# Reordering of the tensor and scalar engines' work inside the attention pipeline loop

A Trainium2 kernel in raw Bass, reviewed for correctness before it was run.

## The reference

~~~python
import numpy as np
import jax
import jax.numpy as jnp
def _softmax(x, axis=-1):
    return jax.nn.softmax(x, axis=axis)
def _gelu(x):
    return jax.nn.gelu(x, approximate=True)
def _silu(x):
    return jax.nn.silu(x)
def _sigmoid(x):
    return jax.nn.sigmoid(x)
def _layernorm(x, axis=-1, eps=1e-05):
    m = jnp.mean(x, axis=axis, keepdims=True)
    v = jnp.var(x, axis=axis, keepdims=True)
    return (x - m) / jnp.sqrt(v + eps)
def _scatter_add(tgt, idx, src, axis=0):
    return tgt.at[idx].add(src)
def _segment_sum(src, seg, n):
    return jax.ops.segment_sum(src, seg, n)
kernel_name = 'mk_audio_tower_d1_tok_audfeat768_r4_e4d5e6'
def setup_inputs(seed: int=0):
    np.random.seed(seed)
    _w = jnp.asarray
    def _rec_inputs():
        import jax
        import jax.numpy as jnp
        _rk = jax.random.key(seed)
        x = -4.65018e-05 + 0.999886 * jax.random.normal(jax.random.fold_in(_rk, 1), (128, 256, 192), jnp.float32)
        return x
    x = _rec_inputs()
    def _L0_tok_setup():
        import jax, jax.numpy as jnp
        import numpy as np
        key = jax.random.key(seed)
        ks = jax.random.split(key, 8)
        B, S, TD, DM = (16, 1024, 192, 192)
        s = 0.02
        return {'text_embeddings': jax.random.normal(ks[0], (B, S, TD), jnp.float32), 'W_w': jax.random.normal(ks[1], (DM, TD), jnp.float32) * s, 'W_b': jax.random.normal(ks[2], (DM,), jnp.float32) * s, 'b': jnp.zeros((DM,), jnp.float32), 'V_w': jax.random.normal(ks[3], (1, DM), jnp.float32) * s, 'V_b': jax.random.normal(ks[4], (1,), jnp.float32) * s, 'P_w': jax.random.normal(ks[5], (DM, TD), jnp.float32) * s, 'P_b': jax.random.normal(ks[6], (DM,), jnp.float32) * s, 'patch_len': 4, 'stride': 2}
    _L0_tok_all = _L0_tok_setup()
    _L0_tok_in = {k: v for k, v in _L0_tok_all.items() if k in ('W_w', 'W_b', 'b', 'V_w', 'V_b', 'P_w', 'P_b')}
    del _L0_tok_all
    def _L0_attn_setup():
        import jax, jax.numpy as jnp
        import numpy as np
        NUM_HEADS = 8
        def _attn(q, k, v, scale):
            a = jax.nn.softmax(jnp.einsum('bhqd,bhkd->bhqk', q, k) * scale, axis=-1)
            return jnp.einsum('bhqk,bhkd->bhqd', a, v)
        key = jax.random.key(seed)
        k1, k2, k3 = jax.random.split(key, 3)
        B, N, C = (8, 256, 192)
        x = jax.random.normal(k1, (B, N, C), dtype=jnp.float32)
        w_qkv = jax.random.normal(k2, (3 * C, C), dtype=jnp.float32) * 0.02
        w_proj = jax.random.normal(k3, (C, C), dtype=jnp.float32) * 0.02
        b_proj = jnp.zeros((C,), dtype=jnp.float32)
        return {'x': x, 'w_qkv': w_qkv, 'w_proj': w_proj, 'b_proj': b_proj}
    _L0_attn_all = _L0_attn_setup()
    _L0_attn_in = {k: v for k, v in _L0_attn_all.items() if k in ('w_qkv', 'w_proj', 'b_proj')}
    del _L0_attn_all
    def _L0_ffn_setup():
        import jax, jax.numpy as jnp
        import numpy as np
        DIM = 192
        HIDDEN = 192
        NUM_EXPERTS = 4
        B, S = (16, 512)
        key = jax.random.key(seed)
        ks = jax.random.split(key, 7)
        sd = 1.0 / np.sqrt(DIM)
        sh = 1.0 / np.sqrt(HIDDEN)
        return {'x': jax.random.normal(ks[0], (B, S, DIM), dtype=jnp.float32), 'router_w': jax.random.uniform(ks[1], (DIM, NUM_EXPERTS), jnp.float32, -sd, sd), 'router_b': jax.random.uniform(ks[2], (NUM_EXPERTS,), jnp.float32, -sd, sd), 'w1': jax.random.uniform(ks[3], (NUM_EXPERTS, DIM, HIDDEN), jnp.float32, -sd, sd), 'b1': jax.random.uniform(ks[4], (NUM_EXPERTS, HIDDEN), jnp.float32, -sd, sd), 'w2': jax.random.uniform(ks[5], (NUM_EXPERTS, HIDDEN, DIM), jnp.float32, -sd, sd), 'b2': jax.random.uniform(ks[6], (NUM_EXPERTS, DIM), jnp.float32, -sd, sd)}
    _L0_ffn_all = _L0_ffn_setup()
    _L0_ffn_in = {k: v for k, v in _L0_ffn_all.items() if k in ('router_w', 'router_b', 'w1', 'b1', 'w2', 'b2')}
    del _L0_ffn_all
    return {'x': x, 'L0_tok_W_w': _L0_tok_in['W_w'], 'L0_tok_W_b': _L0_tok_in['W_b'], 'L0_tok_b': _L0_tok_in['b'], 'L0_tok_V_w': _L0_tok_in['V_w'], 'L0_tok_V_b': _L0_tok_in['V_b'], 'L0_tok_P_w': _L0_tok_in['P_w'], 'L0_tok_P_b': _L0_tok_in['P_b'], 'L0_attn_w_qkv': _L0_attn_in['w_qkv'], 'L0_attn_w_proj': _L0_attn_in['w_proj'], 'L0_attn_b_proj': _L0_attn_in['b_proj'], 'L0_ffn_router_w': _L0_ffn_in['router_w'], 'L0_ffn_router_b': _L0_ffn_in['router_b'], 'L0_ffn_w1': _L0_ffn_in['w1'], 'L0_ffn_b1': _L0_ffn_in['b1'], 'L0_ffn_w2': _L0_ffn_in['w2'], 'L0_ffn_b2': _L0_ffn_in['b2']}
def reference(x, L0_tok_W_w, L0_tok_W_b, L0_tok_b, L0_tok_V_w, L0_tok_V_b, L0_tok_P_w, L0_tok_P_b, L0_attn_w_qkv, L0_attn_w_proj, L0_attn_b_proj, L0_ffn_router_w, L0_ffn_router_b, L0_ffn_w1, L0_ffn_b1, L0_ffn_w2, L0_ffn_b2):
    import jax
    import jax.numpy as jnp
    def _L0_tok_ref(text_embeddings, W_w, W_b, b, V_w, V_b, P_w, P_b, patch_len, stride):
        import jax, jax.numpy as jnp
        import numpy as np
        B, S, TD = text_embeddings.shape
        A = jnp.tanh(jnp.einsum('bst,dt->bsd', text_embeddings, W_w) + W_b + b)
        scores = jnp.einsum('bsd,od->bso', A, V_w)[..., 0] + V_b[0]
        starts = jnp.arange(0, S - patch_len + 1, stride)
        idx = starts[:, None] + jnp.arange(patch_len)
        sw = scores[:, idx]
        w = jax.nn.softmax(sw, axis=-1)
        xw = text_embeddings[:, idx]
        attended = jnp.einsum('bpl,bplt->bpt', w, xw)
        return jnp.einsum('bpt,dt->bpd', attended, P_w) + P_b
    def _L0_attn_ref(x, w_qkv, w_proj, b_proj):
        import jax, jax.numpy as jnp
        import numpy as np
        NUM_HEADS = 8
        def _attn(q, k, v, scale):
            a = jax.nn.softmax(jnp.einsum('bhqd,bhkd->bhqk', q, k) * scale, axis=-1)
            return jnp.einsum('bhqk,bhkd->bhqd', a, v)
        B, N, C = x.shape
        H = NUM_HEADS
        hd = C // H
        g = hd // 3
        scale = hd ** (-0.5)
        qkv = (x @ w_qkv.T).reshape(B, N, 3, H, hd).transpose(2, 0, 3, 1, 4)
        q, k, v = (qkv[0], qkv[1], qkv[2])
        q3, q4, q5 = (q[..., :g], q[..., g:2 * g], q[..., 2 * g:])
        k3, k4, k5 = (k[..., :g], k[..., g:2 * g], k[..., 2 * g:])
        v3, v4, v5 = (v[..., :g], v[..., g:2 * g], v[..., 2 * g:])
        def merge(o):
            return o.transpose(0, 2, 1, 3).reshape(B, N, C // 3)
        x3 = merge(_attn(q4, jnp.concatenate([k3, k4], axis=2), jnp.concatenate([v3, v4], axis=2), scale))
        x4 = merge(_attn(q5, jnp.concatenate([k3, k5], axis=2), jnp.concatenate([v3, v5], axis=2), scale))
        x5 = merge(_attn(q5, jnp.concatenate([k4, k5], axis=2), jnp.concatenate([v4, v5], axis=2), scale))
        out = jnp.concatenate([x3, x4, x5], axis=2)
        return out @ w_proj.T + b_proj
    def _L0_ffn_ref(x, router_w, router_b, w1, b1, w2, b2):
        import jax, jax.numpy as jnp
        import numpy as np
        DIM = 192
        HIDDEN = 192
        NUM_EXPERTS = 4
        B, S = (16, 512)
        logits = jnp.einsum('bsd,de->bse', x, router_w) + router_b
        probs = jax.nn.softmax(logits, axis=-1)
        idx = jnp.argmax(probs, axis=-1)
        dispatch = jax.nn.one_hot(idx, NUM_EXPERTS, dtype=x.dtype)
        h = jnp.einsum('bsd,edh->besh', x, w1) + b1[None, :, None, :]
        h = jax.nn.gelu(h, approximate=False)
        y = jnp.einsum('besh,ehd->besd', h, w2) + b2[None, :, None, :]
        out = jnp.einsum('besd,bse->bsd', y, dispatch)
        out = out + x
        return out
    h = _L0_tok_ref(x, L0_tok_W_w, L0_tok_W_b, L0_tok_b, L0_tok_V_w, L0_tok_V_b, L0_tok_P_w, L0_tok_P_b, 4, 2)
    h = h + _L0_attn_ref(_layernorm(h, axis=-1), L0_attn_w_qkv, L0_attn_w_proj, L0_attn_b_proj)
    h = h + _L0_ffn_ref(_layernorm(h, axis=-1), L0_ffn_router_w, L0_ffn_router_b, L0_ffn_w1, L0_ffn_b1, L0_ffn_w2, L0_ffn_b2)
    return h
_drawn_inputs = setup_inputs
def setup_inputs(seed=0):
    import zlib
    import numpy as np
    out = dict(_drawn_inputs(seed))
    spreads = {'L0_tok_b': (0.0, 2.0), 'L0_attn_b_proj': (0.0, 0.1)}
    factors = {'L0_tok_W_b': 43.384, 'L0_ffn_b1': 4.532}
    for name, (base, spread) in spreads.items():
        noise = np.random.default_rng([zlib.crc32(name.encode()), seed]).standard_normal(out[name].shape)
        drawn = base * np.exp(spread * noise) if base else spread * noise
        out[name] = jnp.asarray(drawn.astype(out[name].dtype))
    for name, factor in factors.items():
        out[name] = (out[name] * factor).astype(out[name].dtype)
    return out
~~~

## The kernel before

This version passed the check below.

Parts that the change does not touch are left out, as marked.

~~~python
import numpy as np
import concourse.bass as bass
from concourse import mybir
from contextlib import ExitStack
F32 = mybir.dt.float32
F16 = mybir.dt.float16
BF16 = mybir.dt.bfloat16
ALU = mybir.AluOpType
ACT = mybir.ActivationFunctionType
AX = mybir.AxisListType
C = 192
CA, CB = 128, 64
NT = 128
NP = 127
NS = 112
S = 256
HEADS, GRP, QUAD = 8, 2, 4
G8 = C // HEADS // 3
SCALE = float(C // HEADS) ** -0.5
EPS = 1e-5
NE = 4
HID = 192
HCH = NE * HID // 128
FAR = 2.0 ** 15
G = 4
SPLITS = (("wqkv", 512), ("wproj", C), ("wrouter", NE), ("w1", NE * HID))
# ... lines 27 to 32 left out
def setup(nc, t, dram):
    with ExitStack() as ctx:
        sb = lambda name, shape, dt: ctx.enter_context(nc.sbuf_tensor(name, shape, dt))
        sem = lambda name: ctx.enter_context(nc.semaphore(name))
# ... lines 37 to 121 left out
def tokenize(nc, t, dram, NB):
    NG = NB // G
    with ExitStack() as ctx:
        sb = lambda name, shape, dt=F32: ctx.enter_context(nc.sbuf_tensor(name, shape, dt))
        ps = lambda name, shape, dt=F32: ctx.enter_context(nc.psum_tensor(name, shape, dt))
        sem = lambda name: ctx.enter_context(nc.semaphore(name))
# ... lines 128 to 337 left out
def norm_terms(nc, t, NB, name):
    with ExitStack() as ctx:
        sb = lambda n, shape: ctx.enter_context(nc.sbuf_tensor(name + n, shape, F32))
        step, var_made, root_made = (ctx.enter_context(nc.semaphore(name + n)) for n in ("step", "var_made", "root_made"))
# ... lines 342 to 371 left out
            nc.scalar.activation(root[:, :], var[:, :], ACT.Sqrt).then_inc(root_made, 1)
def attend(nc, t, NB):
    with ExitStack() as ctx:
        sb = lambda name, shape, dt=F32: ctx.enter_context(nc.sbuf_tensor(name, shape, dt))
        ps = lambda name, shape, dt=F32: ctx.enter_context(nc.psum_tensor(name, shape, dt))
        sem = lambda name: ctx.enter_context(nc.semaphore(name))
        U = 4
        NQ, NK = 3 * HEADS, 3 * HEADS
        K0 = NQ * 32
        scaled, moved = sb("scaled", [128, C]), sb("moved", [128, 1])
        hn = sb("hn", [128, C])
        hx = sb("hx", [128, 2, 2 * C], F16)
        ay = sb("ay", [128, 2 * C], F16)
        att = sb("att", [128, C])
        xt = sb("xt", [128, 3, 128], F16)
        yt = sb("yt", [128, 3, 128], F16)
        raw = sb("raw", [128, 5 * HEADS, G8])
        qk = sb("qk", [128, 2, K0 + NK * 32], F16)
        vn = sb("vn", [128, U, 3 * HEADS * 32])
        kt = sb("kt", [128, U, 3, GRP, 128], F16)
        qt = sb("qt", [128, 2, 2, GRP, 128], F16)
        qm = sb("qm", [128, 2, 3, GRP, 128], F16)
        top = sb("tops", [128, 2, QUAD, 10])
        probs = sb("probs", [128, 2, HEADS, 768])
        ot = sb("ot", [128, 3, 128])
        inv = sb("att_inv", [128, 3, HEADS])
        one = sb("one", [128, 1])
        ones16 = sb("ones16", [128, 128], F16)
        p_ma = ps("p_maxa", [128, 8, 128])
        p_mb = ps("p_maxb", [128, 4, 128])
        p_s = [ps("p_s0", [128, 4, 128]), ps("p_s1", [128, 4, 128])]
        p_s5 = ps("p_s5", [128, 4, 128])
        p_o = ps("p_o", [128, 4, 128])
        p_z = ps("p_z", [128, 512])
        def slots(ring, first, n):
            return qk[:, ring, first:first + n * 32].rearrange("p (s d) -> p s d", d=32)
        consts, zeros, sp_ready = sem("consts"), sem("zeros"), sem("sp_ready")
        pool_scaled, pool_xhi, pool_x = sem("pool_scaled"), sem("pool_xhi"), sem("pool_x")
        pool_yhi, pool_y = sem("pool_yhi"), sem("pool_y")
        pool_khigh, pool_k, pool_qhigh, pool_q, pool_q5 = (sem(n) for n in ("pool_khigh", "pool_k", "pool_qhigh", "pool_q", "pool_q5"))
        dma_x, dma_k, dma_q, dma_y, dma_qm = (sem(n) for n in ("dma_x", "dma_k", "dma_q", "dma_y", "dma_qm"))
        pe_qkv, act_qk, act_v = sem("pe_qkv"), sem("act_qk"), sem("act_v")
        pe_fc = [sem(f"pe_fc{u}") for u in range(4)]
        pe_ma = [sem(f"pe_ma{u}") for u in range(4)]
        pe_mb = [sem(f"pe_mb{u}") for u in range(4)]
        dve_ma = [sem(f"dve_ma{u}") for u in range(4)]
        dve_mb = [sem(f"dve_mb{u}") for u in range(4)]
        dve_min = sem("dve_min")
        pe_half = [sem(f"pe_half{u}") for u in range(4)]
        pe_s1 = [sem(f"pe_s1{u}") for u in range(4)]
        pe_s0 = [sem(f"pe_s0{u}") for u in range(4)]
        act_e5, act_e1, act_e0 = ([sem(f"act_e{n}{u}") for u in range(4)] for n in (5, 1, 0))
        pe_pv = sem("pe_pv")
        act_ot, pe_on, dve_inv, dve_att = sem("act_ot"), sem("pe_on"), sem("dve_inv"), sem("dve_att")
        pe_proj, dve_h = sem("pe_proj"), sem("dve_h")
        block = ctx.enter_context(nc.Block())
        def loop(eng, body):
            for i in range(-4, 3):
                body(i, i % U)
            rounds = (NB - 7) // U
            with eng.Fori(0, rounds) as j:
                for r in range(U):
                    body(j * U + (3 + r), (3 + r) % U)
            for i in range(3 + U * rounds, NB + 3):
                body(i, i % U)
        @block.sync
        def _(sp):
            def ready(signal, count):
                sp.wait_ge(signal, count)
                sp.sem_inc(sp_ready, 1)
            def body(i, r):
                if within(i + 3, NB):
                    ready(pool_x, seen(i + 4))
                    if within(i + 2, NB):
                        ready(pe_qkv, seen(i + 3))
                    sp.dma_start_transpose(xt[:, :, :], hx[:, (r + 1) % 2, :]).then_inc(dma_x, 16)
                if within(i + 2, NB):
                    ready(pool_k, seen(i + 3))
                    if within(i - 2, NB):
                        ready(pe_s0[3], seen(i - 1))
                    sp.dma_start_transpose(kt[:, (r + 2) % U].rearrange("p k g n -> p (k g) n"), qk[:, r % 2, K0:K0 + 768]).then_inc(dma_k, 16)
                    ready(pool_q, seen(i + 3))
                    if within(i, NB):
                        ready(pe_ma[1], seen(i + 1))
                        ready(pe_mb[1], seen(i + 1))
                    sp.dma_start_transpose(qt[:, r % 2].rearrange("p k g n -> p (k g) n"), qk[:, r % 2, 0:512]).then_inc(dma_q, 16)
                if within(i - 2, NB):
                    ready(pool_y, seen(i - 1))
                    if within(i - 3, NB):
                        ready(pe_proj, seen(i - 2))
                    sp.dma_start_transpose(yt[:, :, :], ay[:, :]).then_inc(dma_y, 16)
                if within(i + 1, NB):
                    ready(dve_min, seen(i + 2))
                    ready(pool_q5, seen(i + 2))
                    if within(i - 1, NB):
                        ready(pe_s0[3], seen(i))
                    sp.dma_start_transpose(qm[:, (r + 1) % 2].rearrange("p v g n -> p (v g) n"), qk[:, (r + 1) % 2, 0:768]).then_inc(dma_qm, 16)
            loop(sp, body)
        def z_reader(i, use):
            while not isinstance(i, int) or i >= -4:
                i, use = (i, 0) if use else (i - 1, 1)
                if use == 0 and within(i + 3, NB):
                    return act_v, i + 4
                if use == 1 and within(i - 2, NB):
                    return dve_h, i - 1
            return consts, 0
        @block.tensor
        def _(pe):
            pe.wait_ge(consts, 3)
            full = lambda j: slice(32 * j, 32 * j + 32)
            short = lambda j: slice(32 * j, 32 * j + 24)
            def products(i, r, u):
                g, lo = u // 2, 2 * (u % 2)
                ahead, gm = (1, 1) if u < 2 else (2, 0)
                bm, rk, rq = i + ahead, (r + ahead) % U, (r + ahead) % 2
                a, b, c, d = lo, lo + 1, 2 - lo, 3 - lo
                has_s, has_m = within(i, NB), within(bm, NB)
                def score(o, j, kind, versions):
                    return nc.tensor.matmul(o, kt[full(j), r, kind, g, :], qm[full(j), r % 2, versions, g, :],
                                            start=True, stop=True, skip_group_check=True)
                def maximum(o, j, kind, cols):
                    return nc.tensor.matmul(o, qt[short(j), rq, kind, gm, :], kt[short(j), rk, cols, gm, :],
                                            start=True, stop=True, skip_group_check=True)
                if has_s:
                    if u == 0:
                        pe.wait_ge(dma_qm, seen(16 * (i + 1)))
                    pe.wait_ge(act_e1[u - 1] if u else act_e1[3], seen(i + 1 if u else i))
                    score(p_s[1][:, 0:2, :], b, 0, slice(0, 2))
                if has_m:
                    if u == 2:
                        pe.wait_ge(dma_k, seen(16 * (bm + 1)))
                        pe.wait_ge(dma_q, seen(16 * (bm + 1)))
                    pe.wait_ge(dve_ma[u - 1], seen(i + 2 if u < 3 else i + 3))
                    maximum(p_ma[:, 4:5, :], c, 1, slice(2, 3)).then_inc(pe_fc[u], 1)
                if has_s:
                    pe.wait_ge(act_e5[u - 1] if u else act_e5[3], seen(i + 1 if u else i))
                    score(p_s5[:, 0:2, :], a, 2, slice(1, 3)).then_inc(pe_half[u], 1)
                if has_m:
                    maximum(p_ma[:, 0:2, :], d, 0, slice(0, 2))
                if has_s:
                    score(p_s[1][:, 2:4, :], b, 1, slice(0, 3, 2)).then_inc(pe_s1[u], 1)
                if has_m:
                    maximum(p_ma[:, 2:4, :], d, 1, slice(0, 2))
                    pe.wait_ge(pe_fc[u], seen(bm + 1))
                    maximum(p_ma[:, 5:6, :], d, 1, slice(2, 3)).then_inc(pe_ma[u], 1)
                    pe.wait_ge(dve_mb[u - 1], seen(i + 2 if u < 3 else i + 3))
                    maximum(p_mb[:, 0:2, :], c, 0, slice(0, 2))
                if has_s:
                    pe.wait_ge(act_e0[u - 1] if u else act_e0[3], seen(i + 1 if u else i))
                    score(p_s[0][:, 0:2, :], a, 0, slice(0, 2))
                if has_m:
                    maximum(p_mb[:, 2:4, :], c, 1, slice(0, 2)).then_inc(pe_mb[u], 1)
                if has_s:
                    pe.wait_ge(pe_half[u], seen(2 * i + 1))
                    score(p_s5[:, 2:4, :], b, 2, slice(1, 3)).then_inc(pe_half[u], 1)
                    score(p_s[0][:, 2:4, :], a, 1, slice(0, 3, 2)).then_inc(pe_s0[u], 1)
            def rows(o, x, name, bias=None):
                wa, wl, wb, wbl = t.split[name]
                nc.tensor.matmul(o, x[:, 0, :], wa[:, :], start=True, stop=False)
                nc.tensor.matmul(o, x[:, 0, :], wl[:, :], start=False, stop=False)
                nc.tensor.matmul(o, x[:, 1, :], wb[:, :], start=False, stop=False)
                nc.tensor.matmul(o, x[:, 1, :], wbl[:, :], start=False, stop=False)
                if bias is not None:
                    nc.tensor.matmul(o, ones16[:, :], bias[:, :], start=False, stop=False)
                return nc.tensor.matmul(o, x[:, 2, :], t.third[name][:, :], start=False, stop=True)
            def qkv(i):
                if within(i + 3, NB):
                    pe.wait_ge(dma_x, seen(16 * (i + 4)))
                    pe.wait_ge(*z_reader(i, 0))
                    rows(p_z[:, :], xt, "wqkv").then_inc(pe_qkv, 1)
            def proj(i):
                if within(i - 2, NB):
                    pe.wait_ge(dma_y, seen(16 * (i - 1)))
                    pe.wait_ge(*z_reader(i, 1))
                    rows(p_z[:, 0:C], yt, "wproj", t.bproj).then_inc(pe_proj, 1)
            def outputs(b, r, g, kind):
                if within(b, NB):
                    if kind == 0:
                        pe.wait_ge(act_e0[2 * g + 1], seen(b + 1))
                        if g == 0:
                            pe.wait_ge(act_v, seen(b + 1))
                            pe.wait_ge(dve_att, seen(b))
                    blocks = (slice(0, 2), slice(0, 3, 2), slice(1, 3))[kind]
                    for j in range(QUAD):
                        src = kind * 256 + 64 * j + 16 * g
                        last = nc.tensor.matmul(p_o[32 * j:32 * j + 32, blocks, :], vn[0:NP, r, src:src + 32],
                                                probs[0:NP, r % 2, QUAD * g + j, kind * 256:(kind + 1) * 256]
                                                .rearrange("p (x q) -> p x q", x=2),
                                                start=(kind == 0 and g == 0), stop=(kind == 2 and g == 1), skip_group_check=True)
                    if kind == 2 and g == 1:
                        last.then_inc(pe_pv, 1)
            def outputs_t(i):
                if within(i - 1, NB):
                    pe.wait_ge(act_ot, seen(i))
                    for x in range(3):
                        last = nc.tensor.transpose(p_o[:, x, :], ot[:, x, :], t.ident[:, :])
                    last.then_inc(pe_on, 1)
            def body(i, r):
                before = (r - 1) % U
                products(i, r, 0)
                outputs(i - 1, before, 0, 2)
                outputs(i - 1, before, 1, 0)
                products(i, r, 1)
                outputs(i - 1, before, 1, 1)
                outputs(i - 1, before, 1, 2)
                products(i, r, 2)
                qkv(i)
                outputs_t(i)
                products(i, r, 3)
                proj(i)
                outputs(i, r, 0, 0)
                outputs(i, r, 0, 1)
            loop(pe, body)
        @block.scalar
        def _(act):
            def exponentials(i, r, u):
                if within(i, NB):
                    h = 2 * u
                    act.wait_ge(pe_s1[u], seen(i + 1))
                    nc.scalar.activation(probs[:, r % 2, h + 1, 0:512], p_s[1][:, :, :].rearrange("p x n -> p (x n)"), ACT.Exp,
                                         scale=SCALE).then_inc(act_e1[u], 1)
                    act.wait_ge(pe_half[u], seen(2 * i + 2))
                    nc.scalar.activation(probs[:, r % 2, h:h + 2, 512:768],
                                         p_s5[:, :, :].rearrange("p (h x) n -> p h (x n)", h=2), ACT.Exp, scale=SCALE).then_inc(act_e5[u], 1)
                    act.wait_ge(pe_s0[u], seen(i + 1))
                    nc.scalar.activation(probs[:, r % 2, h, 0:512], p_s[0][:, :, :].rearrange("p x n -> p (x n)"), ACT.Exp,
                                         scale=SCALE).then_inc(act_e0[u], 1)
            def body(i, r):
                exponentials(i, r, 0)
                exponentials(i, r, 1)
                if within(i - 1, NB):
                    act.wait_ge(pe_pv, seen(i))
                    nc.scalar.activation(ot[:, :, :], p_o[:, 0:3, :], ACT.Copy).then_inc(act_ot, 1)
                exponentials(i, r, 2)
                if within(i + 3, NB):
                    act.wait_ge(pe_qkv, seen(i + 4))
                    if within(i + 2, NB):
                        act.wait_ge(pool_q, seen(i + 3))
                    nc.scalar.activation(raw[:, :, :].rearrange("p s d -> p (s d)"), p_z[:, 0:320], ACT.Copy).then_inc(act_qk, 1)
                    nc.scalar.activation(vn[:, (r + 3) % U, :].rearrange("p (s d) -> p s d", d=32)[:, :, 0:G8],
                                         p_z[:, 320:512].rearrange("p (s d) -> p s d", d=G8), ACT.Copy).then_inc(act_v, 1)
                exponentials(i, r, 3)
            loop(act, body)
        @block.vector
        def _(dve):
            nc.vector.memset(qk[:, :, :].rearrange("p m n -> p (m n)"), 0.0)
            nc.vector.memset(vn[:, :, :].rearrange("p m n -> p (m n)"), 0.0).then_inc(zeros, 1)
            nc.vector.memset(ones16[:, :], 1.0).then_inc(consts, 1)
            dve.wait_ge(zeros, 1)
            for ring in range(2):
                last = nc.vector.memset(slots(ring, K0, NK)[:, :, 24:25], 1.0)
            last.then_inc(consts, 1)
            nc.vector.memset(vn[:, :, :].rearrange("p m (s d) -> p (m s) d", d=32)[:, :, G8:G8 + 1], 1.0).then_inc(consts, 1)
            def maxima(i, r, u):
                bm, pair = (i + 1, 2 + (1 - u)) if u < 2 else (i + 2, 1 - (u - 2))
                q = (r + 1) % 2 if u < 2 else r % 2
                if within(bm, NB):
                    dve.wait_ge(pe_ma[u], seen(bm + 1))
                    nc.vector.tensor_reduce(top[:, q, pair, 4:10], p_ma[:, 0:6, 0:NP], AX.X, ALU.max, negate=True).then_inc(dve_ma[u], 1)
                    dve.wait_ge(pe_mb[u], seen(bm + 1))
                    nc.vector.tensor_reduce(top[:, q, pair, 0:4], p_mb[:, :, 0:NP], AX.X, ALU.max, negate=True).then_inc(dve_mb[u], 1)
            def body(i, r):
                maxima(i, r, 0)
                if within(i - 3, NB):
                    dve.wait_ge(dve_h, seen(i - 2))
                    nc.vector.bn_stats(t.stats[:, bass.ds((i - 3) * 6, 6)], t.h[:, bass.ds((i - 3) * C, C)])
                maxima(i, r, 1)
                if within(i + 1, NB):
                    dve.wait_ge(dve_mb[1], seen(i + 2))
                    got = top[:, (r + 1) % 2]
                    four = got[:, :, 0:8].rearrange("p a (e k) -> p a e k", e=2)
                    fifth = got[:, :, 8:10]
                    low = [slots((r + 1) % 2, 256 * x, HEADS)[:, :, 24].rearrange("p (a e) -> p a e", e=2) for x in range(3)]
                    nc.vector.tensor_tensor(low[0], four[:, :, :, 0], four[:, :, :, 1], ALU.min)
                    nc.vector.tensor_tensor(low[1], four[:, :, :, 2], fifth, ALU.min)
                    nc.vector.tensor_tensor(low[2], four[:, :, :, 3], fifth, ALU.min).then_inc(dve_min, 1)
                maxima(i, r, 2)
                if within(i - 1, NB):
                    dve.wait_ge(pe_on, seen(i))
                    on = p_o[:, 0:3, :].rearrange("p x (h d) -> p x h d", d=16)
                    nc.vector.reciprocal(inv[:, :, :], on[:, :, :, G8]).then_inc(dve_inv, 1)
                    dve.wait_ge(dve_inv, seen(i))
                    dve.wait_ge(pool_y, seen(i - 1))
                    nc.vector.tensor_tensor(att[:, :].rearrange("p (x h d) -> p x h d", x=3, d=G8), on[:, :, :, 0:G8],
                                            inv[:, :, :].unsqueeze(3).broadcast_to([128, 3, HEADS, G8]), ALU.mult).then_inc(dve_att, 1)
                maxima(i, r, 3)
                if within(i - 2, NB):
                    b = i - 2
                    dve.wait_ge(pe_proj, seen(b + 1))
                    nc.vector.tensor_tensor(t.h[:, bass.ds(b * C, C)], p_z[:, 0:C], t.h[:, bass.ds(b * C, C)], ALU.add).then_inc(dve_h, 1)
            loop(dve, body)
        @block.gpsimd
        def _(pool):
            nc.gpsimd.memset(one[:, :], 1.0)
            def halves(i, r):
                ring, both = (r + 1) % 2, 2 * HEADS
                q, k = slots(ring, 0, NQ), slots(ring, K0, NK)
                twice = lambda v, n: v.unsqueeze(2).broadcast_to([128, n, 2, G8])
                times = lambda n: one[:, :].unsqueeze(2).unsqueeze(3).broadcast_to([128, n, 2, G8])
                pool.wait_ge(act_qk, seen(i + 4))
                if within(i + 1, NB):
                    pool.wait_ge(dma_k, seen(16 * (i + 2)))
                nc.gpsimd.tensor_tensor(k[:, :, 0:16].rearrange("p s (z d) -> p s z d", z=2), twice(raw[:, both:, :], NK), times(NK), ALU.mult)\
                    .then_inc(pool_khigh, 1)
                pool.wait_ge(pool_khigh, seen(i + 4))
                nc.gpsimd.tensor_tensor(k[:, :, 16:24], raw[:, both:, :], k[:, :, 0:8], ALU.subtract).then_inc(pool_k, 1)
                if within(i + 1, NB):
                    pool.wait_ge(dma_qm, seen(16 * (i + 2)))
                nc.gpsimd.tensor_tensor(q[:, 0:both, :].rearrange("p s (z d) -> p s z d", z=2)[:, :, :, 0:G8],
                                        twice(raw[:, 0:both, :], both), times(both), ALU.mult).then_inc(pool_qhigh, 1)
                pool.wait_ge(pool_qhigh, seen(i + 4))
                nc.gpsimd.tensor_tensor(q[:, 0:both, 8:16], raw[:, 0:both, :], q[:, 0:both, 0:8], ALU.subtract).then_inc(pool_q, 1)
                pool.wait_ge(pool_q, seen(i + 4))
                nc.gpsimd.tensor_tensor(q[:, both:NQ, 0:24], q[:, HEADS:both, 0:24],
                                        one[:, :].unsqueeze(2).broadcast_to([128, HEADS, 24]), ALU.mult).then_inc(pool_q5, 1)
            def body(i, r):
                if within(i + 4, NB):
                    b = i + 4
                    nc.gpsimd.tensor_tensor(scaled[:, :], t.h[:, bass.ds(b * C, C)], t.rstd[:, bass.ds(b, 1)].broadcast_to([128, C]), ALU.mult)
                    nc.gpsimd.tensor_copy(moved[:, :], t.shift[:, bass.ds(b, 1)]).then_inc(pool_scaled, 1)
                    pool.wait_ge(pool_scaled, seen(b + 1))
                    nc.gpsimd.tensor_tensor(hn[:, :], scaled[:, :], moved[:, :].broadcast_to([128, C]), ALU.add)
                    if within(i + 2, NB):
                        pool.wait_ge(dma_x, seen(16 * (i + 3)))
                    nc.gpsimd.tensor_tensor(hx[:, r % 2, 0:C], scaled[:, :], moved[:, :].broadcast_to([128, C]), ALU.add).then_inc(pool_xhi, 1)
                    pool.wait_ge(pool_xhi, seen(b + 1))
                    nc.gpsimd.tensor_tensor(hx[:, r % 2, C:2 * C], hn[:, :], hx[:, r % 2, 0:C], ALU.subtract).then_inc(pool_x, 1)
                if within(i + 3, NB):
                    halves(i, r)
                if within(i - 1, NB):
                    pool.wait_ge(dve_att, seen(i))
                    if within(i - 2, NB):
                        pool.wait_ge(dma_y, seen(16 * (i - 1)))
                    nc.gpsimd.tensor_tensor(ay[:, 0:C], att[:, :], one[:, :].broadcast_to([128, C]), ALU.mult).then_inc(pool_yhi, 1)
                    pool.wait_ge(pool_yhi, seen(i))
                    nc.gpsimd.tensor_tensor(ay[:, C:2 * C], att[:, :], ay[:, 0:C], ALU.subtract).then_inc(pool_y, 1)
            loop(pool, body)
def feed_forward(nc, t, dram, NB):
    NG = NB // G
    NW = G * NT
    U = 4
    with ExitStack() as ctx:
        sb = lambda name, shape, dt=F32: ctx.enter_context(nc.sbuf_tensor(name, shape, dt))
        ps = lambda name, shape, dt=F32: ctx.enter_context(nc.psum_tensor(name, shape, dt))
        sem = lambda name: ctx.enter_context(nc.semaphore(name))
        hn = sb("f_hn", [128, 2, C])
        hx = sb("f_hx", [128, 2, G, 2 * C], F16)
        xt = sb("f_xt", [128, U, G, 3, 128], F16)
        res = sb("f_res", [128, U, G, C])
        pk = sb("f_pk", [128, U, G, 128], F16)
        pkt = sb("f_pkt", [128, 2, G, 128], F16)
        logit = sb("logit", [128, G, NE])
        top = sb("top", [128, G])
        ranked = sb("ranked", [128, G, NE])
        best = sb("best", [128, G])
        gel = sb("gel", [128, 2, NW])
        ghi = sb("gel_hi", [128, 3, NW], F16)
        glo = sb("gel_lo", [128, 3, NW], F16)
        out_sb = sb("out_sb", [128, 2, G, C])
        one = sb("f_one", [128, 1])
        p_log = ps("f_log", [128, G, NE])
        p_w = [ps(f"f_w{i}", [128, 512]) for i in range(3)]
        p_y = [ps(f"f_y{i}", [128, 512]) for i in range(G)]
        act_ln, pool_hi, pool_x, consts = sem("f_act_ln"), sem("f_pool_hi"), sem("f_pool_x"), sem("f_consts")
        dma_x, dma_pk, sp_ready = sem("f_dma_x"), sem("f_dma_pk"), sem("f_sp_ready")
        pe_log = sem("f_pe_log")
        steps = [sem(f"f_pick{k}") for k in range(6)]
        dve_pick = sem("f_dve_pick")
        pe_w = [sem(f"f_pe_w{c}") for c in range(HCH)]
        act_g = [sem(f"f_act_g{c}") for c in range(HCH)]
        act_hi = [sem(f"f_act_hi{c}") for c in range(HCH)]
        dve_lo = [sem(f"f_dve_lo{c}") for c in range(HCH)]
        pe_w2 = [sem(f"f_pe_w2{c}") for c in range(HCH - 1)]
        pe_y, dve_y = sem("f_pe_y"), sem("f_dve_y")
        stored = [sem("stored_even"), sem("stored_odd")]
        block = ctx.enter_context(nc.Block())
        def loop(eng, body):
            for i in range(-2, 3):
                body(i, i % U, (i - 1) // 2)
            rounds = (NG - 5) // U
            with eng.Fori(0, rounds) as j:
                for r in range(U):
                    body(j * U + (3 + r), (3 + r) % U, j * 2 + (2 + r) // 2)
            for i in range(3 + U * rounds, NG + 1):
                body(i, i % U, (i - 1) // 2)
        @block.sync
        def _(sp):
            def ready(signal, count):
                sp.wait_ge(signal, count)
                sp.sem_inc(sp_ready, 1)
            def body(i, r, half):
                if within(i - 1, NG):
                    ready(dve_y, seen(i * G))
                    for lo, hi in ((0, NS), (NS, NP)):
                        dst = dram["out"][bass.ds(i - 1, 1), :, lo:hi, :].rearrange("g b p d -> p (g b) d")
                        sp.dma_start(dst, out_sb[lo:hi, (r - 1) % 2, :, :]).then_inc(stored[(r - 1) % 2], 16)
                if within(i + 1, NG):
                    ready(dve_pick, seen(i + 2))
                    ready(pool_x, seen((i + 2) * G))
                    if within(i - 1, NG):
                        ready(pe_w[HCH - 1], seen(i))
                        ready(pe_w2[0], seen(i))
                    sp.dma_start_transpose(pkt[:, (r + 1) % 2], pk[:, (r + 1) % U].rearrange("p g n -> p (g n)")).then_inc(dma_pk, 16)
                if within(i + 2, NG):
                    ready(pool_x, seen((i + 3) * G))
                    if within(i - 2, NG):
                        ready(pe_w[HCH - 1], seen(i - 1))
                    sp.dma_start_transpose(xt[:, (r + 2) % U].rearrange("p g k n -> p (g k) n"),
                                           hx[:, r % 2].rearrange("p g n -> p (g n)")).then_inc(dma_x, 16)
            loop(sp, body)
            for par in range(2):
                sp.wait_ge(stored[par], 32 * ((NG + 1 - par) // 2))
        @block.tensor
        def _(pe):
            (wa, wal, wb, wbl), wc = t.split["w1"], t.third["w1"]
            (ra, ral, rb, rbl), rc = t.split["wrouter"], t.third["wrouter"]
            def router(i, r):
                if within(i + 1, NG):
                    pe.wait_ge(dma_x, seen(16 * (i + 2)))
                    pe.wait_ge(steps[0], seen(i + 1))
                    for k in range(G):
                        x = xt[:, (r + 1) % U, k]
                        o = p_log[:, k, :]
                        nc.tensor.matmul(o, x[:, 0, :], ra[:, :], start=True, stop=False)
                        nc.tensor.matmul(o, x[:, 0, :], ral[:, :], start=False, stop=False)
                        nc.tensor.matmul(o, x[:, 1, :], rb[:, :], start=False, stop=False)
                        nc.tensor.matmul(o, x[:, 1, :], rbl[:, :], start=False, stop=False)
                        last = nc.tensor.matmul(o, x[:, 2, :], rc[:, :], start=False, stop=True)
                    last.then_inc(pe_log, 1)
            def up(i, r, c):
                if within(i, NG):
                    if c == 0:
                        pe.wait_ge(dma_x, seen(16 * (i + 1)))
                        pe.wait_ge(dma_pk, seen(16 * (i + 1)))
                    if c >= 3:
                        pe.wait_ge(act_g[c - 3], seen(i + 1))
                    else:
                        pe.wait_ge(act_g[c + 3], seen(i))
                    cols = slice(c * 128, (c + 1) * 128)
                    x, o = xt[:, r], p_w[c % 3][:, :]
                    nc.tensor.matmul(o, wa[:, cols], x[:, :, 0, :], start=True, stop=False)
                    nc.tensor.matmul(o, wal[:, cols], x[:, :, 0, :], start=False, stop=False)
# ... lines 814 to 942 left out
def audio_tower(nc, dram, NB):
    t = Tensors()
    with ExitStack() as ctx:
        sb = lambda name, shape, dt=F32: ctx.enter_context(nc.sbuf_tensor(name, shape, dt))
# ... lines 947 to 960 left out
        with ExitStack() as first:
            own = lambda name, shape: first.enter_context(nc.sbuf_tensor(name, shape, F32))
            t.below, t.above = own("below", [128, 128]), own("above", [128, 128])
            half = lambda name, shape: first.enter_context(nc.sbuf_tensor(name, shape, F16))
# ... lines 965 to 972 left out
def kernel(x, L0_tok_W_w, L0_tok_W_b, L0_tok_b, L0_tok_V_w, L0_tok_V_b, L0_tok_P_w, L0_tok_P_b,
# ... lines 974 to 978 left out
    NB = x.shape[0]
# ... lines 980 to 1006 left out
    dram = {n: nc.dram_tensor("in_" + n, a.shape, mybir.dt.from_np(a.dtype), kind="ExternalInput").ap() for n, a in arr.items()}
    dram["out"] = nc.dram_tensor("out", (NB // G, G, NP, C), F32, kind="ExternalOutput").ap()
# ... lines 1009 to 1012 left out
~~~

## The change

The change reschedules one trip of `attend`. All three group-0 value products of a block now run at the end of its own trip, and the group-1 products follow early in the next trip. `qkv(i)` moves ahead of `products(i, r, 2)` and `proj(i)` ahead of `products(i, r, 3)`, while the scalar engine empties the qkv result before its third round of exponentials. The aim is to free `p_z` sooner and give the gpsimd, DMA and vector chains more slack, with the arithmetic unchanged.

~~~diff
--- before.py
+++ after.py
@@ -568,20 +568,20 @@
                     last.then_inc(pe_on, 1)
             def body(i, r):
                 before = (r - 1) % U
                 products(i, r, 0)
-                outputs(i - 1, before, 0, 2)
                 outputs(i - 1, before, 1, 0)
+                outputs(i - 1, before, 1, 1)
                 products(i, r, 1)
-                outputs(i - 1, before, 1, 1)
                 outputs(i - 1, before, 1, 2)
+                qkv(i)
                 products(i, r, 2)
-                qkv(i)
                 outputs_t(i)
+                proj(i)
                 products(i, r, 3)
-                proj(i)
                 outputs(i, r, 0, 0)
                 outputs(i, r, 0, 1)
+                outputs(i, r, 0, 2)
             loop(pe, body)
         @block.scalar
         def _(act):
             def exponentials(i, r, u):
@@ -601,16 +601,16 @@
                 exponentials(i, r, 1)
                 if within(i - 1, NB):
                     act.wait_ge(pe_pv, seen(i))
                     nc.scalar.activation(ot[:, :, :], p_o[:, 0:3, :], ACT.Copy).then_inc(act_ot, 1)
-                exponentials(i, r, 2)
                 if within(i + 3, NB):
                     act.wait_ge(pe_qkv, seen(i + 4))
                     if within(i + 2, NB):
                         act.wait_ge(pool_q, seen(i + 3))
                     nc.scalar.activation(raw[:, :, :].rearrange("p s d -> p (s d)"), p_z[:, 0:320], ACT.Copy).then_inc(act_qk, 1)
                     nc.scalar.activation(vn[:, (r + 3) % U, :].rearrange("p (s d) -> p s d", d=32)[:, :, 0:G8],
                                          p_z[:, 320:512].rearrange("p (s d) -> p s d", d=G8), ACT.Copy).then_inc(act_v, 1)
+                exponentials(i, r, 2)
                 exponentials(i, r, 3)
             loop(act, body)
         @block.vector
         def _(dve):
~~~

## The check

The check is the build for the chip, then a run in the instruction-level simulator with its race detector on. The run must end, and the outputs must be finite and agree with the reference within bounds. The ways it can end:

A. it passes
B. a data race: two accesses to the same memory (SBUF, PSUM or DRAM) that nothing orders, a PSUM bank conflict among them
C. a semaphore race: a wait that different increments can meet, or an increment or clear that is not ordered with a wait and can change what the wait sees
D. deadlock or hang: instructions wait on each other for ever, whether the build finds the cycle, the simulator stops, or the run times out
E. NaN or inf turns up in an output or on the way
F. wrong values: finite, but they differ from the reference by more than the check allows
G. a read of memory that was never written or still holds another tile's data, or an access out of bounds
H. the build refuses the kernel: no space, an operand or instruction that the hardware rules do not allow, or a check of the builder such as low-precision accumulation
I. the chip stops the program with an error

## The review, before the run

**p_o.** Each block still issues its products as (0,0), (0,1), (0,2), (1,0), (1,1), (1,2). `start` is set only on the first and `pe_pv` is raised on the last. Nothing else writes `p_o` in between: `outputs_t(i)` follows (1,2) of block i-1, and `pe.wait_ge(dve_att, seen(b))` guards the next start. Safe.

**probs.** The moved `outputs(i, r, 0, 2)` reads heads 0..3, columns 512:768. `products(i, r, 1)` and `products(i, r, 2)` have already waited for `act_e5[0]` and `act_e5[1]` at i+1. Ring reuse is held by the scalar engine's `pe_pv` wait one trip earlier. Safe.

**vn, raw, ot.** The write of vn slot (i+3)%4 replaces block i-1 and still follows `act.wait_ge(pe_pv, seen(i))`. `raw` is held by `pool_q`, and `ot` by the `pe_on`/`dve_att`/`pe_pv` chain. Safe.

**p_z.** `qkv(i)` waits for `dve_h` ≥ i-2 (the add of trip i-1), and `proj(i)` waits for `act_v` ≥ i+4. Both copies now precede exponentials 2. Safe.

**Deadlock.** `qkv(i)` needs `dma_x` from SP trip i, which needs `pool_x` and `pe_qkv` from trip i-1. The scalar copy needs `pool_q` ≥ i+3, from `halves(i-1)`. `proj(i)` needs `pool_y` ≥ i-1, also from trip i-1. None depends on `products` 2 or 3 of the same trip. No cycle found, prologue and tail included.

**DMA semaphores.** `dma_k` and `dma_q` each serve every block. SP trip i issues the transposes of block i+2, and `products(i, r, 2)` waits for `dma_k` and `dma_q` ≥ 16(i+3). Such a count is unambiguous only if the next transpose on that semaphore cannot start before this one is complete.

SP trip i+1 issues the next `dma_k` after these waits:
- `pool_x` ≥ i+5, from gpsimd trip i, which waits on `dma_x` only.
- `pe_qkv` ≥ i+4, from `qkv(i)`.
- `pool_k` ≥ i+4, from `halves(i)`. That needs `act_qk` ≥ i+4, hence `qkv(i)`, and `dma_k` ≥ 16(i+2), which is the transpose before the one in question.
- `pe_s0[3]` ≥ i, from trip i-1.
- the last waits of SP trip i, `dve_min` ≥ i+2 among them, which reaches only `products(i, r, 1)`.

Before the change, `qkv(i)` followed `products(i, r, 2)`. So `pe_qkv` and `act_qk` both implied that the tensor engine had seen `dma_k` and `dma_q` at 16(i+3). Now `qkv(i)` precedes that wait and the implication is gone. No other path replaces it.

For `dma_q` at i=-2, `pool_q` adds no wait for `dma_qm` (the guard `within(i + 1, NB)` in `halves` is false), and `pe_ma[1]`/`pe_mb[1]` reach only `products(i, r, 1)`.

With numbers: at i=-2, SP issues block 0's `dma_k` and `products(-2)` will wait for 16. `qkv(-2)` may now finish first, so `halves(-2)` raises `pool_k` to 2. SP trip -1 then issues block 1's `dma_k` on the same semaphore. Increments from either transfer can now meet the wait for 16, and so can the gpsimd wait for 16 in `halves(-1)`. The same holds on every trip of the loop.

Sharing the SP queue does not settle it. The Trainium skill, "DMA: Bandwidth & Descriptors", says completion is not FIFO per issuing engine and that two in-flight DMAs on one semaphore can pass a wait early. `stored_even`/`stored_odd` in `feed_forward` shows the two-semaphore form for overlapping transfers.

The other DMA semaphores stay serialised: `dma_x` through `pe_qkv`, `dma_y` through `pe_proj`, and `dma_qm` through `pool_q` and `dve_min`.

Shapes, dtypes, bank counts and numerics are untouched. In practice the earlier transpose will usually land first, so values would likely be right. The doubt is whether the detector treats transfers on one queue as ordered.

Least trust: `qkv(i)` ahead of the `dma_k`/`dma_q` waits in `products(i, r, 2)`.

A 0.25, B 0.08, C 0.60, D 0.03, E 0.005, F 0.015, G 0.01, H 0.005, I 0.005

Forecast: C.

## The result

The version failed with a semaphore race.

~~~text
SemaphoreRace: SP (I-2120) increments semaphore 144:dma_k from 16 to 32 and is not ordered after PE (I-2471)'s wait for it >= 16, which can be met by SP (I-2109) (incremented it to 16) and also by this update: on hardware the wait may pass after either.
~~~

## The repair

A later version passed the same check. Against the failing version:

~~~diff
--- before.py
+++ after.py
@@ -441,18 +441,20 @@
                 sp.sem_inc(sp_ready, 1)
             def body(i, r):
                 if within(i + 3, NB):
                     ready(pool_x, seen(i + 4))
                     if within(i + 2, NB):
                         ready(pe_qkv, seen(i + 3))
                     sp.dma_start_transpose(xt[:, :, :], hx[:, (r + 1) % 2, :]).then_inc(dma_x, 16)
                 if within(i + 2, NB):
                     ready(pool_k, seen(i + 3))
+                    if within(i + 1, NB):
+                        ready(pe_fc[2], seen(i + 2))
                     if within(i - 2, NB):
                         ready(pe_s0[3], seen(i - 1))
                     sp.dma_start_transpose(kt[:, (r + 2) % U].rearrange("p k g n -> p (k g) n"), qk[:, r % 2, K0:K0 + 768]).then_inc(dma_k, 16)
                     ready(pool_q, seen(i + 3))
                     if within(i, NB):
                         ready(pe_ma[1], seen(i + 1))
                         ready(pe_mb[1], seen(i + 1))
                     sp.dma_start_transpose(qt[:, r % 2].rearrange("p k g n -> p (k g) n"), qk[:, r % 2, 0:512]).then_inc(dma_q, 16)
                 if within(i - 2, NB):
~~~

## Why

**The fault.** In the tensor engine's `body`, `qkv(i)` now stands before `products(i, r, 2)`. The waits `pe.wait_ge(dma_k, seen(16 * (bm + 1)))` and its `dma_q` twin stand inside `products(i, r, 2)`, with bm = i+2. They tell the tensor engine that block i+2's transposes have landed.

SP issues the next `dma_k` transpose, for block i+3, in trip i+1. Before that it waits for `pe_qkv` ≥ i+4 and `pool_k` ≥ i+4. In the passing version both counts followed `qkv(i)`, and `qkv(i)` followed `products(i, r, 2)`. SP therefore could not issue block i+3's transpose until the tensor engine had seen block i+2's land. After the change both counts can arrive earlier.

**The message.** The first `dma_k` transpose is issued at i = -2 and raises the semaphore to 16. The second is issued at i = -1 and raises it to 32. `products(-2, r, 2)` waits for 16. In the new order `qkv(-2)` can run first and raise `pe_qkv` to 2. The scalar copy raises `act_qk` to 2, `halves(-2)` raises `pool_k` to 2, and SP issues the second transpose. The wait for 16 may then be met by a mix of increments from two transfers.

**A second route, also removed.** The scalar engine used to run `exponentials(i, r, 2)` before the qkv copy. For i ≥ 0 those exponentials wait on semaphores raised inside `products(i, r, 2)`, so `act_qk` implied the `dma_k` wait by that road as well. Moving the copy up removed it. At i = -2 and -1 it never existed, because `within(i, NB)` is false. By this count, moving `qkv(i)` alone would still race at the start; that is not run.

**The repair.** `ready(pe_fc[2], seen(i + 2))` makes SP trip i wait for the `pe_fc[2]` increment with bm = i+1. That increment comes from `products(i-1, r, 2)`, after its `dma_k` and `dma_q` waits for 16(i+2). The guard `within(i + 1, NB)` matches the trips in which it is raised, so the first transpose is not held.

This is a cure. When SP raises `dma_k` towards 16(i+3), the previous transfer has fully landed. The gpsimd wait for 16(i+2) in `halves(i)` may still execute after that issue, but whichever update meets it, the data it asks for is there. The wait sits after the trip's own `dma_x` transpose, so it does not hold that transfer back. It comes before the `dma_q` transpose in SP's order, so it covers that one too.

The repair keeps the moves of `outputs`, `proj`, `qkv` and the scalar copy, and the version passes. The `outputs` and `proj` moves have no part in the fault.

**Not settled.** The tool names `dma_k` only. By the same reasoning `dma_q` had lost its ordering at the start, in SP trip -1, where `pool_q` adds no wait for `dma_qm` and the guard `within(i, NB)` leaves out the waits for `pe_ma[1]` and `pe_mb[1]`, but no report shows it.

## On a chip

It can do harm: the Trainium skill's "DMA: Bandwidth & Descriptors" says that completion is not FIFO per issuing engine, and that two DMAs in flight on one semaphore can let a wait pass before the earlier has fully landed, which was observed on trn2 in one test program as stale partitions. By the code, the tensor engine could then read part of `kt` too early for the maxima, or gpsimd could overwrite `qk` while it is still being read. Whether, and how often, that would happen with these transposes is not shown.

## The review in hindsight

The review was right. The deciding step was to ask, for each DMA semaphore, what keeps the next transfer from starting before the last is known complete, and to find that "`qkv(i)` precedes that wait and the implication is gone". Its example at trip -2, a wait for 16 that block 0's and block 1's `dma_k` transposes can both meet, matches the tool's message.

It has one real gap. It says that "`pe_qkv` and `act_qk` both implied" the wait through `qkv(i)` alone. It does not mention that the scalar engine's old order, `exponentials(i, r, 2)` before the copy, gave `act_qk` a separate path from i = 0 on. Its claim "The same holds on every trip of the loop" therefore also needs the scalar move, which it never cites for this.

It was right to list the gpsimd wait in `halves(-1)` beside the tensor engine's, since in the failing version that wait could be met early too. The repair adds an edge from the tensor engine alone and passes, which fits the criterion stated at the head of the review's DMA paragraph: the next transpose must not start before this one is complete.

## What to carry to other kernels

When work is moved within an engine's loop, list the waits it has moved ahead of, and ask which other engines relied on its signal as proof that those waits had passed. For a DMA semaphore shared by successive transfers, find the chain from "someone waited for the full count" to the next issue, and check it in the first trips as well, where guards remove some of the links. Issuing the transfers from one engine does not supply that chain. If a reorder breaks it, one wait on a signal raised after the old wait can restore it without undoing the reorder.
